# A change to a kernel

A Trainium2 kernel in raw Bass. Each change is traced through the code before it is run; then its result is given, and at the end why.

## The kernel

This version passes the check below. Parts that the changes do not touch are left out, as marked.

~~~python
from contextlib import ExitStack
import numpy as np
import concourse.bass as bass
from concourse import mybir
F32 = mybir.dt.float32
BF16 = mybir.dt.bfloat16
F16 = mybir.dt.float16
I32 = mybir.dt.int32
F8 = mybir.dt.float8e4
FR = mybir.dt.float32r
U8 = mybir.dt.uint8
ALU = mybir.AluOpType
ACT = mybir.ActivationFunctionType
AX = mybir.AxisListType
P = 128
D = 128
DQ = 64
H = 8
EA = 16
HID = 64
GT = 4
GE = GT * P
# ... lines 23 to 26 left out
ROW = D + 2 * H
# ... lines 28 to 40 left out
    def sem(name):
        if name not in held:
            held[name] = ctx.enter_context(nc.semaphore(name))
        return held[name]
# ... lines 45 to 63 left out
def program(nc, a, out):
# ... lines 65 to 73 left out
    parts = {kind: nc.dram_tensor(f"parts_{kind}", [2 * EA, G * GE], F32, kind="Internal").ap()
             for kind in ("sh", "ea")}
# ... lines 76 to 107 left out
        sem = semaphores(nc, whole)
# ... lines 109 to 126 left out
        def sb(name, shape, dt=F32):
            return ctx.enter_context(nc.sbuf_tensor("c_" + name, shape, dt))
        dst = sb("dst", [P, TILES], I32)
        later = sb("later", [P, TILES], I32)
        same = sb("same", [P, TILES])
# ... lines 132 to 157 left out
def build_by_lists(nc, sem, a, T, flag, value, same_row, ident, dinv, first_edge, last_edge, has_edges, NB, NP, G):
    LO = NP // HI
# ... lines 160 to 174 left out
    with ExitStack() as ctx:
        def sb(name, shape, kind=F32):
            return ctx.enter_context(nc.sbuf_tensor("lists_" + name, shape, kind))
# ... lines 178 to 199 left out
        rows = [sb(f"rows{s}", [P, 2, GE], I32) for s in range(2)]
# ... lines 201 to 221 left out
        rows_ps = [ctx.enter_context(nc.psum_tensor(f"lists_rows_ps{r}", [P, 2, 512], F32)) for r in range(3)]
        turn_ps = [ctx.enter_context(nc.psum_tensor(f"lists_turn_ps{s}", [P, 512], F32)) for s in range(2)]
# ... lines 224 to 270 left out
        def _(act):
            def body():
# ... lines 273 to 284 left out
                def count_inside(m, par):
                    sign(rows[m % 2][:, par, :], GE, below, of_pair[m][par])
# ... lines 287 to 313 left out
        def _(pool):
            def body():
# ... lines 316 to 325 left out
                for m in range(M + 1):
                    if m < M:
                        pool.wait_ge(row_ready, m + 1)
                        for par, b in enumerate(of_pair[m]):
                            nc.gpsimd.indirect_dma_start(
                                rows[m % 2][:, par, :], None, a["dst"].rearrange("o (g e) -> (o g) e", e=GE),
# ... lines 332 to 343 left out
        def _(dve):
            def body():
# ... lines 346 to 350 left out
                def find_row(m):
                    at = slice(2 * m, 2 * m + len(of_pair[m]))
# ... lines 353 to 356 left out
                def find_start(m):
                    at = slice(2 * m, 2 * m + len(of_pair[m]))
# ... lines 359 to 460 left out
        def _(pe):
            def body():
# ... lines 463 to 470 left out
                def multiply(m, j):
# ... lines 472 to 475 left out
                    for i in range(BATCH):
# ... lines 477 to 480 left out
                        mm = nc.tensor.matmul(rows_ps[t % 3][:, side, col * LO:(col + 1) * LO],
# ... lines 482 to 484 left out
                        if at == TILE - 1 and i < BATCH - 1:
                            mm.then_inc(tiled, 1)
                        elif i == BATCH - 1:
                            mm.then_inc(hot_used, 1)
# ... lines 489 to 495 left out
def build_adjacency(nc, sem, a, T_flat, dt, parts, flag, value, q_first, same_row, ident, dinv, first_edge, last_edge,
# ... lines 497 to 506 left out
    with ExitStack() as ctx:
        def sb(name, shape, kind=F32):
            return ctx.enter_context(nc.sbuf_tensor(tag + name, shape, kind))
# ... lines 510 to 541 left out
        e_part = [sb(f"e_part{n}", [P, 2, CUT], FR) for n in range(2)]
# ... lines 543 to 551 left out
        before = sb("before", [P, NB])
# ... lines 553 to 564 left out
        deg_ps = ctx.enter_context(nc.psum_tensor(tag + "deg_ps", [P, 512], F32))
# ... lines 566 to 597 left out
        def _(sp):
            def body():
# ... lines 600 to 608 left out
                flat = {kind: a[f"{kind}_t"].rearrange("f e -> (f e)").rearrange("(p c) -> p c", p=P)
                        for kind in ("sh", "ea")}
# ... lines 611 to 615 left out
                def load_keys(k, s):
# ... lines 617 to 620 left out
                    if s == 0:
# ... lines 622 to 624 left out
                        for n, kind in enumerate(("sh", "ea")):
# ... lines 626 to 628 left out
                both_keys(slice(0, WE), 0)
            where(nc, sp, flag, value, body)
        @block.scalar
        def _(act):
            def body():
# ... lines 634 to 651 left out
                def stored(kind, row):
                    rows = parts[kind][row * EA:(row + 1) * EA, :]
                    return rows.rearrange("f e -> (f e)").rearrange("(p c) -> p c", p=P)
                STORES = [[(n, kind, part_n)] for part_n in range(2) for n, kind in enumerate(("sh", "ea"))]
# ... lines 656 to 830 left out
        def _(pe):
            def body():
# ... lines 833 to 835 left out
                def match(k, s):
# ... lines 837 to 847 left out
                    for j in range(WT):
                        mm = nc.tensor.matmul(deg_ps[:, 0:NB], one_lo[s][:, j, :], one_hi[s][:, j, :],
                                              start=False, stop=False, skip_group_check=True)
                    mm.then_inc(onehot_used, 1)
# ... lines 852 to 859 left out
def propagate(nc, sem, a, T, flag, value, parts, q_first, ident, dinv, x_res, feats, by_block, NB, halves, G):
    RING = 5
    WIDE_RING = 3
# ... lines 863 to 878 left out
    with ExitStack() as ctx:
        def sb(name, shape, dt=F32):
            return ctx.enter_context(nc.sbuf_tensor(name, shape, dt))
        ring = [sb(f"t_ring{r}", [P, WIDE], U8) for r in range(RING)]
        wide = [sb(f"t_wide{r}", [P, WIDE], FR) for r in range(WIDE_RING)]
        U = [sb(f"scaled{p}", [P, NB, D], FR) for p in range(2)]
# ... lines 885 to 889 left out
        e_part = [[sb(f"e_part{n}_{s}", [P, 2, CUT], FR) for s in range(2)] for n in range(2)]
        zeros_q = sb("hop_zeros_q", [P, DQ])
        acc = [ctx.enter_context(nc.psum_tensor(f"acc{c}", [P, 512], F32)) for c in range(7)]
# ... lines 893 to 939 left out
        def _(sp):
            def body():
                sp.dma_start(x_res[:], by_block(a["x_s"])).then_inc(x_in, 16)
                sp.wait_ge(zeros_set, 1)
                for m in range(TOTAL):
# ... lines 945 to 952 left out
                    if n is not None:
                        if n >= 2:
                            sp.wait_ge(e_taken, n - 1)
                        for kind_n, kind in enumerate(("sh", "ea")):
# ... lines 957 to 959 left out
                    if n is not None:
                        sp.wait_ge(e_cast, n + 1)
                        sp.wait_ge(e_taken, n + 1)
                        for part in range(2):
                            for kind_n, kind in enumerate(("sh", "ea")):
                                rows = flat(parts[kind][part * EA:(part + 1) * EA, :])
                                sp.dma_start(rows[:, n * CUT:(n + 1) * CUT],
# ... lines 967 to 974 left out
        def _(pe):
            def body():
# ... lines 977 to 987 left out
                for m in range(TOTAL):
                    k, half, b = place(m)
                    if quad_at(m) is not None:
# ... lines 991 to 996 left out
                    for p in range(2):
                        for c, (lo, n) in enumerate(chunks[half]):
# ... lines 999 to 1003 left out
                            mm = nc.tensor.matmul(acc[c][:, 0:n], U[p][:, b, :], wide[m % WIDE_RING][:, lo:lo + n],
                                                  start=(b == 0 and p == 0), stop=(b == NB - 1 and p == 1),
                                                  skip_group_check=True)
                            if b == NB - 1 and p == 1 and c < len(chunks[half]) - 1:
                                mm.then_inc(acc_done, 1)
                    mm.then_inc(t_used, 1)
# ... lines 1010 to 1025 left out
        def _(act):
            def body():
                def widen(m):
# ... lines 1029 to 1031 left out
                    at = slice(SHARE, widened(m))
# ... lines 1033 to 1039 left out
                for m in range(-AHEAD, TOTAL):
# ... lines 1041 to 1051 left out
                    if own_at(m) is not None:
                        round_up(own_at(m) + 1, own_at(m))
                    if quad_at(m) is not None and quad_at(m)[0] < HOPS - 1:
# ... lines 1055 to 1057 left out
                    if n is not None:
# ... lines 1059 to 1070 left out
        def _(dve):
            def body():
# ... lines 1073 to 1120 left out
                for m in range(-AHEAD, TOTAL):
# ... lines 1122 to 1132 left out
                    if left[0] is not None:
                        remainder(*left[0])
                        left[0] = None
                    if own_at(m) is not None:
# ... lines 1137 to 1141 left out
                    if quad_at(m) is not None:
# ... lines 1143 to 1150 left out
                    if n is not None:
# ... lines 1152 to 1160 left out
def propagate_full(nc, sem, a, T, flag, value, in_order, ident, dinv, x_res, feats, by_block, NB, halves):
    STEPS = 2 * NB
    RING = max(r for r in range(1, 8) if STEPS % r == 0)
# ... lines 1164 to 1170 left out
    with ExitStack() as ctx:
        def sb(name, shape, dt=F32):
            return ctx.enter_context(nc.sbuf_tensor("full_" + name, shape, dt))
        ring = [sb(f"t_ring{r}", [P, WIDE]) for r in range(RING)]
        U = sb("scaled", [P, NB, D])
# ... lines 1176 to 1178 left out
        acc = [ctx.enter_context(nc.psum_tensor(f"full_acc{c}", [P, 512], F32)) for c in range(7)]
# ... lines 1180 to 1221 left out
        def _(pe):
            def body():
                def hop(k):
                    pe.wait_ge(u_ready, k + 1)
                    for half in range(2):
# ... lines 1227 to 1230 left out
                        for b in range(NB):
                            m = half * NB + b
                            pe.wait_ge(t_in[m % RING], 16 * (k * TURNS + m // RING + 1))
                            for c, (lo, n) in enumerate(chunks[half]):
                                mm = nc.tensor.matmul(acc[c][:, 0:n], U[:, b, :], ring[m % RING][:, lo:lo + n],
                                                      start=(b == 0), stop=(b == NB - 1))
                                if b == NB - 1 and c < len(chunks[half]) - 1:
                                    mm.then_inc(acc_done, 1)
                            mm.then_inc(t_used, 1)
# ... lines 1240 to 1322 left out
def first_layer(nc, a, whole_sem, spent, NB, ident, x_res, feats, dinv, x1_table, q_out, q_place, q_table, G):
    Q = [(b, min(4, NB - b)) for b in range(0, NB, 4)]
    NQ = len(Q)
    with ExitStack() as ctx:
        def sb(name, shape, dt=F32):
            return ctx.enter_context(nc.sbuf_tensor(f"l0_{name}", shape, dt))
# ... lines 1329 to 1332 left out
        def sem(name):
            held = ctx.enter_context(nc.semaphore(f"l0_{name}"))
            spent.append(held.num)
            return held
# ... lines 1337 to 1414 left out
        def _(pe):
# ... lines 1416 to 1421 left out
            def multiply(q):
# ... lines 1423 to 1425 left out
                for j in range(Q[q][1]):
                    mm = nc.tensor.matmul(y_ps[q % 2][:, j * D:(j + 1) * D], f_t[q % 2][:, j, :], w[:], start=True, stop=True)
                mm.then_inc(multiplied, 1)
# ... lines 1429 to 1435 left out
            def queries(q):
# ... lines 1437 to 1441 left out
                for j in range(Q[q][1]):
                    mm = nc.tensor.matmul(q_ps[q % 2][:, j * DQ:(j + 1) * DQ], x_t[q % 2][:, j, :], wqd[:],
                                          start=True, stop=True)
                mm.then_inc(q_done, 1)
# ... lines 1446 to 1540 left out
def node_layer(nc, whole_sem, spent, tag, NB, N, ident, x_res, feats, weight, bias, out, a, q_out, q_place, q_table, G):
    with ExitStack() as ctx:
        def sb(name, shape, dt=F32):
            return ctx.enter_context(nc.sbuf_tensor(f"{tag}_{name}", shape, dt))
# ... lines 1545 to 1548 left out
        def sem(name):
            held = ctx.enter_context(nc.semaphore(f"{tag}_{name}"))
            spent.append(held.num)
            return held
        with_q = q_out is not None
# ... lines 1554 to 1566 left out
        if bias is not None:
# ... lines 1568 to 1581 left out
        if bias is not None:
# ... lines 1583 to 1618 left out
        def on(i, lag):
            return not isinstance(i, int) or 0 <= i - lag < NB
        def later(b):
            return not isinstance(b, int) or b >= 2
        n_w = 16 * (1 + (bias is not None) + (1 + H) * with_q)
        @block.sync
        def _(sp):
            sp.dma_start(w[:], weight).then_inc(w_in, 16)
            if bias is not None:
# ... lines 1628 to 1653 left out
        def _(pool):
# ... lines 1655 to 1657 left out
            def step(b, s):
                if not on(b, 0):
# ... lines 1660 to 1678 left out
        def _(pe):
# ... lines 1680 to 1702 left out
            def step(i, s):
                if on(i, 0):
                    turn(i, s)
                if on(i, 1):
                    multiply(i - 1, 1 - s)
                if with_q and on(i, 2):
                    turn_x(i - 2, s)
                if with_q and on(i, 3):
# ... lines 1711 to 1713 left out
        def _(act):
# ... lines 1715 to 1735 left out
            def step(i, s):
                if on(i, 0):
                    copy_f(i, s)
                if on(i, 1):
                    root(i - 1, 1 - s)
                if with_q and on(i, 2):
                    copy_x(i - 2, s)
                if with_q and on(i, 3):
# ... lines 1744 to 1746 left out
        def _(dve):
            if bias is not None:
# ... lines 1749 to 1776 left out
            def step(i, s):
                if on(i, 1):
                    measure(i - 1, 1 - s)
                if on(i, 2):
# ... lines 1781 to 1789 left out
        def sb(name, shape, dt=F32):
            return ctx.enter_context(nc.sbuf_tensor(f"s_{name}", shape, dt))
# ... lines 1792 to 1797 left out
        same = sb("same", [P, B, P])
# ... lines 1799 to 1923 left out
            nc.vector.tensor_scalar(src_low[:], src_raw[:], P - 1, None, ALU.bitwise_and).then_inc(src_set, 1)
            nc.vector.tensor_scalar(src_high[:], src_raw[:], 7, None, ALU.logical_shift_right).then_inc(src_set, 1)
            dve.wait_ge(src_set, 2)
            nc.vector.scalar_tensor_tensor(out=src_s[:], in0=src_low[:], scalar=float(NB), in1=src_high[:],
                                           op0=ALU.mult, op1=ALU.add).then_inc(src_set, 1)
            dve.wait_ge(src_set, 3)
def edge_attention(nc, a, whole_sem, spent, parts, x1_table, src_ix, q_first, same_row, neg_table, keep_table, sums_table, ident,
                   fpos, G):
    N = G // 2
    BATCH = 4
    before = list(spent)
    spent.clear()
    NBATCH = -(-N // BATCH)
    LAG = 7
    VR = 8
    XR = 3
    K = 2 * GT
    with ExitStack() as ctx:
        def sb(name, shape, dt=F32):
            return ctx.enter_context(nc.sbuf_tensor(f"e_{name}", shape, dt))
        def pair(name, shape, dt=F32):
            return [sb(f"{name}{s}", shape, dt) for s in range(2)]
        def sem(name):
            held = ctx.enter_context(nc.semaphore(f"e_{name}"))
            spent.append(held.num)
            return held
        def sems(name):
            return [sem(f"{name}0"), sem(f"{name}1")]
        w_all_f = sb("w_all_f", [4 * EA, 4 * D])
# ... lines 1953 to 1958 stand in the diff
        w2k = sb("w2k", [2 * HID, DQ])
        w2v = sb("w2v", [2 * HID, D])
        ones = sb("ones", [P, 2 * H])
        by_head = sb("by_head", [P, 2 * H])
        head_sum = sb("head_sum", [P, BATCH, 8 * H])
        iota_i = sb("iota_i", [P, P], I32)
        iota = sb("iota", [P, P])
        x_rows = [sb(f"x_rows{s}", [P, K, D]) for s in range(XR)]
        q_rows = pair("q_rows", [P, GT, 2, DQ])
        sh = pair("sh", [P, GE], FR)
        ea = pair("ea", [P, GE], FR)
        same = pair("same", [P, GE])
        x_t = pair("x_t", [P, 2, GE])
        q_t = pair("q_t", [P, GE])
        x_gk = pair("x_gk", [P, 2, GE])
        x_gv = sb("x_gv", [P, VR, 2, GE])
        hid_k = pair("hid_k", [P, GE])
        hid_v = sb("hid_v", [P, VR, GE])
        rkq = sb("rkq", [P, GE])
        prod = pair("prod", [P, GE])
        neg = pair("neg", [P, 2 * P + 1])
        keep = pair("keep", [P, 2 * P + 1])
        top = sb("top", [P, 2 * P])
        most = sb("most", [P, 2 * P])
        drop = sb("drop", [P, 2 * P])
        weight = sb("weight", [P, 2 * P])
        lsum = sb("lsum", [P, 2 * P])
        w_t = pair("w_t", [P, BATCH * K * H])
        ml_t = pair("ml_t", [P, BATCH * K * 2 * H])
        lw = sb("lw", [P, K * H, D // H])
        weighted = pair("weighted", [P, K, D])
        spot = pair("spot", [P, K, P])
        out_rows = pair("out_rows", [P, K, ROW])
        turn_ps = ctx.enter_context(nc.psum_tensor("e_turn_ps", [P, 2, GE], F32))
        ring_ps = [ctx.enter_context(nc.psum_tensor(f"e_ring_ps{s}", [P, 2, GE], F32)) for s in range(2)]
        q_ps = ctx.enter_context(nc.psum_tensor("e_q_ps", [P, GE], F32))
        score_ps = ctx.enter_context(nc.psum_tensor("e_score_ps", [P, 2 * P], F32))
        w_in = sem("w_in")
# ... lines 1997 to 2002 stand in the diff
        sh_in = sems("sh_in")
        ea_in = sems("ea_in")
        q_in = sems("q_in")
        same_in = sems("same_in")
        flag_in = sems("flag_in")
        stored = sems("stored")
        p_xt, p_gk, p_gv, p_hid, p_q = sem("p_xt"), sem("p_gk"), sem("p_gv"), sem("p_hid"), sem("p_q")
        p_lk, p_rk, p_score = sem("p_lk"), sem("p_rk"), sem("p_score")
        p_lv, p_rv, p_seg, p_wt = sem("p_lv"), sem("p_rv"), sem("p_seg"), sem("p_wt")
        a_xt, a_hid, a_exp, a_wt, a_out, a_rows = (sem("a_xt"), sem("a_hid"), sem("a_exp"), sem("a_wt"), sem("a_out"),
                                                   sem("a_rows"))
        v_gk, v_gv, v_q, v_rkq, v_prod = sem("v_gk"), sem("v_gv"), sem("v_q"), sem("v_rkq"), sem("v_prod")
        v_spot, v_lw, v_weighted = sem("v_spot"), sem("v_lw"), sem("v_weighted")
        v_top, v_most, v_drop, v_lsum = sem("v_top"), sem("v_most"), sem("v_drop"), sem("v_lsum")
        block = ctx.enter_context(nc.Block())
        n_w = 16 * 12
        def group(i, g):
            return g * N + i
        def on(i):
            return 0 <= i < N
        def chain_at(i):
            n, p = divmod(i - BATCH, BATCH)
            return n if p == 0 and 0 <= n < NBATCH else None
        def scored_by(n):
            return min((n + 1) * BATCH, N)
        ITERATIONS = range(-1, N + LAG + 1)
        @block.sync
        def _(sp):
            clear_spent(sp, before)
# ... lines 2032 to 2048 left out
            def load(i):
                s = i % 2
                cols = [slice(group(i, g) * GE, (group(i, g) + 1) * GE) for g in range(2)]
                if i >= 2:
                    sp.wait_ge(p_gv, i - 1)
                for g in range(2):
                    sp.dma_start(sh[s][g * 64:(g + 1) * 64, :].bitcast(F32),
                                 parts["sh"][:, cols[g]].unsqueeze(1).to_broadcast([2 * EA, 2, GE])).then_inc(sh_in[s], 16)
# ... lines 2057 to 2068 left out
                    sp.dma_start(same[s][g * 64:(g + 1) * 64, :],
                                 same_row[:, cols[g]].to_broadcast([64, GE])).then_inc(same_in[s], 16)
            def load_flags(n):
                s = n % 2
                rows = slice(n * 2 * K, (n + 1) * 2 * K)
                if n >= 2:
                    sp.wait_ge(v_most, n - 1)
                    sp.wait_ge(v_lsum, n - 1)
                for dst, table in ((neg, neg_table), (keep, keep_table)):
                    sp.dma_start(dst[s][:, 0:2 * P],
                                 table[rows, :].unsqueeze(1).to_broadcast([2 * K, H, 2 * P])).then_inc(flag_in[s], 16)
            def store(j):
                sp.wait_ge(a_out, j + 1)
                sp.wait_ge(a_rows, j + 1)
                sp.dma_start(sums_table[j * 2 * GE:(j + 1) * 2 * GE, :].rearrange("(e k) r -> e (k r)", k=K),
                             out_rows[j % 2][:].rearrange("e k r -> e (k r)")).then_inc(stored[j % 2], 16)
            load(0)
            sp.wait_ge(w_cut, 2)
            for n, cut in enumerate((w_hi, w_lo)):
                sp.dma_start(stack[n:P:2, :].bitcast(F32), cut[:].bitcast(F32)).then_inc(stacked, 16)
            load(1)
            for i in ITERATIONS:
                if on(i - LAG - 1):
                    store(i - LAG - 1)
                if i >= 0 and i % BATCH == 0 and i // BATCH < NBATCH:
                    load_flags(i // BATCH)
                if i >= 0 and on(i + 2):
                    load(i + 2)
            for s in range(2):
                sp.wait_ge(stored[s], 16 * len(range(s, N, 2)))
# ... lines 2099 to 2104 stand in the diff
            nc.gpsimd.memset(q_t[1][:, GE - 1:GE], 0.0).then_inc(const, 1)
            for s in range(2):
                nc.gpsimd.memset(neg[s][:, 2 * P:2 * P + 1], -BIG).then_inc(const, 1)
                nc.gpsimd.memset(keep[s][:, 2 * P:2 * P + 1], 0.0).then_inc(const, 1)
            pool.wait_ge(heads, 2)
            nc.gpsimd.affine_select(out=by_head[:], in_=ones[:], compare_op=ALU.is_ge, fill=0.0, base=0,
                                    pattern=[[-(DQ // H), 2 * H]], channel_multiplier=1).then_inc(heads, 1)
            pool.wait_ge(heads, 3)
            for p in range(BATCH):
                nc.gpsimd.affine_select(out=head_sum[:, p, p * 2 * H:(p + 1) * 2 * H], in_=by_head[:],
                                        compare_op=ALU.is_ge, fill=0.0, base=DQ // H - 1,
                                        pattern=[[DQ // H, 2 * H]], channel_multiplier=-1).then_inc(const, 1)
            for i in range(N):
                if i >= XR:
                    pool.wait_ge(p_xt, i - XR + 1)
                for g in range(2):
                    for t in range(GT):
                        at = group(i, g) * GT + t
                        nc.gpsimd.indirect_dma_start(
                            x_rows[i % XR][:, g * GT + t, :], None, x1_table,
                            bass.IndirectOffsetOnAxis(ap=src_ix[:, at:at + 1], axis=0)).then_inc(x_got[i % XR], 16)
        @block.tensor
# ... lines 2127 to 2132 stand in the diff
                return on(i - LAG) if n in (2, 3) else on(i)
            def ring_bank(m):
                before = m - 2
                while before >= 0 and not exists(before):
                    before -= 2
                if before >= 0:
                    i, n = divmod(before, 5)
                    if n == 0:
                        pe.wait_ge(v_gk, i + 1)
                    elif n == 1:
                        pe.wait_ge(v_gv, i + 1)
                    elif n == 2:
                        pe.wait_ge(v_lw, i - LAG + 1)
                    elif n == 3:
                        pe.wait_ge(v_weighted, i - LAG + 1)
                    else:
                        pe.wait_ge(v_prod, i + 1)
                return ring_ps[m % 2]
            def spread_out(j, i):
                pe.wait_ge(v_weighted, j + 1)
# ... lines 2153 to 2160 stand in the diff
                mm.then_inc(p_seg, 1)
            def turn_weights(n, i):
                pe.wait_ge(a_exp, n + 1)
                pe.wait_ge(v_lsum, n + 1)
                if i < N:
                    pe.wait_ge(a_hid, i + 1)
                if i - LAG - 1 >= 0:
                    pe.wait_ge(a_out, i - LAG)
                if n >= 1:
                    pe.wait_ge(a_wt, 3 * n)
                for c, src in enumerate((weight, most, lsum)):
                    for v in range(2):
                        at = c % 2 * 2 * P + v * P
                        tr = nc.tensor.transpose(turn_ps[:, c // 2, at:at + P], src[:, v * P:(v + 1) * P], ident[:])
                tr.then_inc(p_wt, 1)
            def scores(i):
                n, p = divmod(i, BATCH)
                pe.wait_ge(v_prod, i + 1)
                if p == 0 and n >= 1:
                    pe.wait_ge(v_drop, n)
                by_half = prod[i % 2][:].rearrange("r (v u e) -> r u v e", v=2, u=2)
                for u in range(2):
                    mm = nc.tensor.matmul(
                        score_ps[u * 64:(u + 1) * 64, :].rearrange("r (v e) -> r v e", v=2),
                        head_sum[:, p, :], by_half[:, u, :, :], start=(p == 0),
                        stop=(p == BATCH - 1 or i == N - 1), skip_group_check=True)
                mm.then_inc(p_score, 1)
            def keys_and_radial(i):
                s = i % 2
                pe.wait_ge(v_gk, i + 1)
                pe.wait_ge(a_hid, i + 1)
                bank = ring_bank(5 * i + 4)
                for g in range(2):
                    mm = nc.tensor.matmul(bank[g * 64:(g + 1) * 64, 1, :], w2k[g * 64:(g + 1) * 64, :],
                                          hid_k[s][g * 64:(g + 1) * 64, :], start=True, stop=True)
                mm.then_inc(p_rk, 1)
                for g in range(2):
                    mm = nc.tensor.matmul(bank[g * 64:(g + 1) * 64, 0, :], wlin_k[:], x_gk[s][:, g, :],
                                          start=True, stop=True)
                mm.then_inc(p_lk, 1)
            def values(i, j):
                bank = ring_bank(5 * i + 2)
                for k in range(K):
                    at = slice(k % GT * P, (k % GT + 1) * P)
                    mm = nc.tensor.matmul(bank[:, k // GT, at], x_gv[:, j % VR, k // GT, at], wlin_v[:],
                                          start=True, stop=True)
                mm.then_inc(p_lv, 1)
            def radial_values(i, j):
                bank = ring_bank(5 * i + 3)
                for t in range(GT):
                    at = slice(t * P, (t + 1) * P)
                    for g in range(2):
                        rows = slice(g * 64, (g + 1) * 64)
                        mm = nc.tensor.matmul(bank[:, g, at], hid_v[rows, j % VR, at], w2v[rows, :],
                                              start=True, stop=True)
                mm.then_inc(p_rv, 1)
            def turn_x(r, i):
                pe.wait_ge(x_got[r % XR], 16 * K * (r // XR + 1))
                if r >= 1:
# ... lines 2220 to 2227 stand in the diff
                tr.then_inc(p_xt, 1)
            def hidden(r):
                s = r % 2
                pe.wait_ge(ea_in[s], 32 * (r // 2 + 1))
                pe.wait_ge(a_xt, r + 1)
                for n in range(2):
                    mm = nc.tensor.matmul(turn_ps[:, n, :], stack[:, (2 + n) * D:(3 + n) * D], ea[s][:],
                                          start=True, stop=True)
                mm.then_inc(p_hid, 1)
            def turn_q(r):
                s = r % 2
                pe.wait_ge(q_in[s], 32 * (r // 2 + 1))
                if r >= 1:
                    pe.wait_ge(v_q, r)
                for t in range(GT):
                    tr = nc.tensor.transpose(q_ps[:, t * P:(t + 1) * P], q_rows[s][:, t, :, :].rearrange("p g q -> p (g q)"), ident[:])
                tr.then_inc(p_q, 1)
            def gates(r, n, done):
                s = r % 2
# ... lines 2247 to 2262 stand in the diff
                    turn_x(i + 1, i)
                if on(j):
                    radial_values(i, j)
                if on(i + 1):
# ... lines 2267 to 2272 stand in the diff
                if on(j):
                    spread_out(j, i)
                if on(i + 1):
                    gates(i + 1, 1, p_gv)
        @block.scalar
        def _(act):
            act.wait_ge(w_in, n_w)
            nc.scalar.copy(w_hi[:], w_all_f[:]).then_inc(w_cut, 1)
            def keep_rows(j):
                n, p = divmod(j, BATCH)
                act.wait_ge(p_seg, j + 1)
                if j >= 2:
                    act.wait_ge(stored[j % 2], 16 * (j // 2))
                nc.scalar.copy(out_rows[j % 2][:, :, 0:D].rearrange("e (g t) d -> e g t d", g=2),
                               turn_ps[:].rearrange("e g (t d) -> e g t d", d=D)).then_inc(a_out, 1)
                act.wait_ge(a_wt, 3 * n + 3)
                nc.scalar.copy(out_rows[j % 2][:, :, D:ROW],
                               ml_t[n % 2][:, p * K * 2 * H:(p + 1) * K * 2 * H].rearrange("e (k c) -> e k c", k=K)
                               ).then_inc(a_rows, 1)
            def keep_weights(n):
                act.wait_ge(p_wt, n + 1)
                if n >= 2:
                    act.wait_ge(v_lw, BATCH * (n - 1))
                    act.wait_ge(a_rows, BATCH * (n - 1))
                by_tile = ml_t[n % 2][:].rearrange("e (pg t c) -> e t pg c", t=GT, c=2 * H)
                for c, into in enumerate((w_t[n % 2][:].rearrange("e (pg t h) -> e t pg h", t=GT, h=H),
                                          by_tile[:, :, :, 0:H], by_tile[:, :, :, H:2 * H])):
                    at = c % 2 * 2 * P
                    nc.scalar.copy(into, turn_ps[:, c // 2, at:at + 2 * P].rearrange("e (t pg h) -> e t pg h", t=GT, h=H)
                                   ).then_inc(a_wt, 1)
            def keep_x(r):
                act.wait_ge(p_xt, r + 1)
                if r >= 2:
                    act.wait_ge(v_gv, r - 1)
                nc.scalar.copy(x_t[r % 2][:], turn_ps[:]).then_inc(a_xt, 1)
            def keep_hidden(r):
                act.wait_ge(p_hid, r + 1)
                if r >= 2:
                    act.wait_ge(p_rk, r - 1)
                nc.scalar.activation(hid_k[r % 2][:], turn_ps[:, 0, :], ACT.Relu, bias=b1[0][:, 0:1])
                if r >= VR:
                    act.wait_ge(p_rv, r - VR + 1)
                nc.scalar.activation(hid_v[:, r % VR, :], turn_ps[:, 1, :], ACT.Relu,
                                     bias=b1[1][:, 0:1]).then_inc(a_hid, 1)
# ... lines 2317 to 2329 stand in the diff
                    nc.scalar.activation(weight[:], drop[:], ACT.Exp).then_inc(a_exp, 1)
        @block.vector
        def _(dve):
            dve.wait_ge(w_cut, 1)
            nc.vector.tensor_tensor(w_lo[:], w_all_f[:], w_hi[:].bitcast(F32), ALU.subtract).then_inc(w_cut, 1)
# ... lines 2335 to 2340 stand in the diff
                if i >= 2:
                    dve.wait_ge(p_lk, i - 1)
                nc.vector.tensor_tensor(x_gk[i % 2][:], ring_ps[(5 * i) % 2][:], x_t[i % 2][:], ALU.mult).then_inc(v_gk, 1)
            def gate_values(i):
                dve.wait_ge(p_gv, i + 1)
                if i >= VR:
                    dve.wait_ge(p_lv, i - VR + 1)
                nc.vector.tensor_tensor(x_gv[:, i % VR, :, :], ring_ps[(5 * i + 1) % 2][:], x_t[i % 2][:],
                                        ALU.mult).then_inc(v_gv, 1)
            def find_spots(j):
                if j >= 2:
                    dve.wait_ge(p_seg, j - 1)
                nc.vector.tensor_tensor(spot[j % 2][:], iota[:].unsqueeze(1).to_broadcast([P, K, P]),
                                        fpos[:, j * K:(j + 1) * K].unsqueeze(2).to_broadcast([P, K, P]),
                                        ALU.is_equal).then_inc(v_spot, 1)
            def weigh(i, j):
                n, p = divmod(j, BATCH)
                dve.wait_ge(p_lv, j + 1)
                dve.wait_ge(a_wt, 3 * n + 3)
                if j >= 1:
                    dve.wait_ge(v_weighted, j)
                nc.vector.tensor_tensor(lw[:], ring_ps[(5 * i + 2) % 2][:].rearrange("e g (th c) -> e (g th) c", c=D // H),
                                        w_t[n % 2][:, p * K * H:(p + 1) * K * H].unsqueeze(2).to_broadcast([P, K * H, D // H]),
                                        ALU.mult).then_inc(v_lw, 1)
            def finish_values(i, j):
                dve.wait_ge(p_rv, j + 1)
                dve.wait_ge(v_lw, j + 1)
                if j >= 2:
                    dve.wait_ge(p_seg, j - 1)
                nc.vector.tensor_tensor(weighted[j % 2][:].rearrange("e k d -> e (k d)"),
                                        ring_ps[(5 * i + 3) % 2][:].rearrange("e g c -> e (g c)"),
                                        lw[:].rearrange("e k c -> e (k c)"), ALU.mult).then_inc(v_weighted, 1)
            def spread_queries(i):
                s = i % 2
                dve.wait_ge(p_q, i + 1)
                dve.wait_ge(same_in[s], 32 * (i // 2 + 1))
                if i >= 2:
                    dve.wait_ge(v_rkq, i - 1)
                if i >= 1:
                    dve.wait_ge(v_q, i)
                nc.vector.tensor_tensor_scan(out=q_t[s][:], data0=same[s][:], data1=q_ps[:],
                                             initial=q_t[1 - s][:, GE - 1:GE], op0=ALU.mult, op1=ALU.add).then_inc(v_q, 1)
            def keys(i):
                s = i % 2
                bank = ring_ps[(5 * i + 4) % 2]
                dve.wait_ge(p_rk, i + 1)
                dve.wait_ge(v_q, i + 1)
                if i >= 1:
                    dve.wait_ge(v_prod, i)
                nc.vector.tensor_tensor(rkq[:], bank[:, 1, :], q_t[s][:], ALU.mult).then_inc(v_rkq, 1)
                dve.wait_ge(p_lk, i + 1)
                dve.wait_ge(v_rkq, i + 1)
# ... lines 2393 to 2399 stand in the diff
                if n >= 1:
# ... lines 2401 to 2406 stand in the diff
                nc.vector.tensor_tensor_scan(out=most[:, ::-1], data0=neg[s][:, 2 * P:0:-1], data1=top[:, ::-1],
                                             initial=-BIG, op0=ALU.add, op1=ALU.max).then_inc(v_most, 1)
                dve.wait_ge(v_most, n + 1)
                if n >= 1:
                    dve.wait_ge(a_exp, n)
                nc.vector.tensor_tensor(drop[:], score_ps[:], most[:], ALU.subtract).then_inc(v_drop, 1)
            def add_weights(n):
                s = n % 2
                dve.wait_ge(a_exp, n + 1)
                if n >= 1:
                    dve.wait_ge(p_wt, n)
                nc.vector.tensor_tensor_scan(out=lsum[:, ::-1], data0=keep[s][:, 2 * P:0:-1], data1=weight[:, ::-1],
                                             initial=0.0, op0=ALU.mult, op1=ALU.add).then_inc(v_lsum, 1)
            for i in ITERATIONS:
                j = i - LAG
                if on(i):
                    gate_keys(i)
                if on(j):
                    find_spots(j)
                if on(i):
                    gate_values(i)
# ... lines 2428 to 2441 stand in the diff
    TILES = G * GT
    K = 2 * GT
    HALF = N // 2
    B = next_table.shape[0] // P
    W = B * P
    PART = HALF * GT
    with ExitStack() as ctx:
        def sb(name, shape, dt=F32):
            return ctx.enter_context(nc.sbuf_tensor(f"o_{name}", shape, dt))
        def sem(name):
            return ctx.enter_context(nc.semaphore(f"o_{name}"))
        rows = sb("rows", [P, NB, ROW])
        more = sb("more", [P, NB, ROW])
        heads = sb("heads", [P, 2, K, ROW])
        start = sb("start", [P, TILES], I32)
        later = sb("later", [P, TILES], I32)
        link = sb("link", [P, TILES + 1])
        apart = sb("apart", [H, TILES + 1])
        sums = sb("sums", [P, W])
        top = sb("top", [H, TILES])
        drop = sb("drop", [H, TILES])
        most = sb("most", [H, W])
        dens = sb("dens", [H, TILES])
        run_dens = sb("run_dens", [H, W])
        ones = sb("ones", [H, D])
        spread = sb("spread", [H, D])
        next_rows = sb("next_rows", [P, B, ROW])
        peak = sb("peak", [P, NB, H])
        fall = [sb(f"fall{n}", [P, NB, H]) for n in range(2)]
# ... lines 2471 to 2505 left out
        def _(pool):
# ... lines 2507 to 2517 left out
            for b in range(NB):
                nc.gpsimd.indirect_dma_start(
                    rows[:, b, :], None, sums_table,
# ... lines 2521 to 2583 left out
        def _(dve):
# ... lines 2585 to 2608 left out
            for n in range(4):
                dve.wait_ge(spread_done, n + 1)
                at = slice(n * PART, (n + 1) * PART)
# ... lines 2612 to 2626 left out
            chain(nc.vector.tensor_tensor(peak[:], rows[:, :, D:D + H], more[:, :, D:D + H], ALU.max))
            chain(nc.vector.tensor_tensor(fall[0][:], rows[:, :, D:D + H], peak[:], ALU.subtract))
            chain(nc.vector.tensor_tensor(fall[1][:], more[:, :, D:D + H], peak[:], ALU.subtract))
            for n, src in enumerate((rows, more)):
# ... lines 2631 to 2636 left out
            for n, src in enumerate((rows, more)):
                chain(nc.vector.tensor_tensor(scale[n][:], scale[n][:], inverse[:], ALU.mult))
                chain(nc.vector.tensor_tensor(by_head(src), by_head(src), of_head(scale[n]), ALU.mult))
            chain(nc.vector.tensor_tensor(feats[:], rows[:, :, 0:D], more[:, :, 0:D], ALU.add))
_OUT = ((6250, 128), "float32")
def kernel(**inputs):
# ... lines 2643 to 2648 left out
    def rows(v, n):
# ... lines 2650 to 2659 left out
    def padded_to(t, n):
        return np.concatenate([t, np.stack([np.zeros(t.shape[1:], np.int32)] * (n - t.shape[0]))]) if n > t.shape[0] else t
# ... lines 2662 to 2669 left out
    arrays = {
        "x": rows(v["x"], np_rows),
        "x_s": rows(v["x"], np_rows).reshape(-1, P, D).transpose(1, 0, 2).reshape(np_rows, D),
# ... lines 2673 to 2675 left out
        "pairs": np.concatenate([np.stack([src, dst], axis=1), np.full((SLOTS, 2), n_nodes, np.int32)]),
# ... lines 2677 to 2683 left out
        "ea_t": rows(v["edge_attr_16"], padded).T, "sh_t": rows(v["edge_attr_16_n2"], padded).T,
# ... lines 2685 to 2701 left out
~~~

## The check

Each version is built for the chip and then run in the instruction-level simulator with its race detector on. The run must end, and the outputs must be finite and agree with the reference within bounds. A version can fail by a data race, a semaphore race, a deadlock, NaN or inf, wrong values, a read of memory that it has not written, or a refusal by the build. The simulator fills memory that was never written with NaN and refuses most reads of bytes that still belong to an earlier tile. The race detector takes semaphore waits and drains, with what follows from them, as order. Queue order serves between TensorE's matmuls and transposes, except in the row-tile case below; on another engine it does not order a compute instruction's write after an earlier compute instruction's read, whatever the distance. It also counts as data races, when nothing orders them, two engines on one PSUM bank and 32-partition quadrant, reads included; two matmuls from different row tiles of one tiling mode into one bank and quadrant; and two Pool instructions in which different Q7 cores both read or both write the same 16 partitions, the cores being counted from each operand's start partition. A wait on an engine's compute instruction covers its earlier compute instructions. Most reads of SBUF or PSUM bytes last written under another tensor's name are refused, padding included.

## Change 1, to the kernel above

~~~diff
--- before.py
+++ after.py
@@ -1953,6 +1953,8 @@
         w_hi = sb("w_hi", [4 * EA, 4 * D], FR)
         w_lo = sb("w_lo", [4 * EA, 4 * D], FR)
         stack = sb("stack", [P, 4 * D], FR)
+        gate_w = sb("gate_w", [P, 2, 2 * D], FR)
+        of_group = sb("of_group", [P, 2])
         wlin_k = sb("wlin_k", [D, DQ])
         wlin_v = sb("wlin_v", [D, D])
         b1 = [sb(f"b1_{n}", [2 * HID, 1]) for n in range(2)]
@@ -1997,6 +1999,8 @@
         w_clear = sem("w_clear")
         w_cut = sem("w_cut")
         stacked = sem("stacked")
+        group_set = sem("group_set")
+        gates_set = sem("gates_set")
         const = sem("const")
         heads = sem("heads")
         x_got = [whole_sem(f"x_got{s}") for s in range(XR)]
@@ -2099,6 +2103,9 @@
         @block.gpsimd
         def _(pool):
             nc.gpsimd.memset(w_all_f[:], 0.0).then_inc(w_clear, 1)
+            for g in range(2):
+                nc.gpsimd.memset(of_group[g * 64:(g + 1) * 64, g:g + 1], 1.0).then_inc(group_set, 1)
+                nc.gpsimd.memset(of_group[(1 - g) * 64:(2 - g) * 64, g:g + 1], 0.0).then_inc(group_set, 1)
             nc.gpsimd.iota(iota_i[:], [[1, P]], base=0, channel_multiplier=0).then_inc(const, 1)
             nc.gpsimd.memset(ones[:], 1.0).then_inc(heads, 1)
             nc.gpsimd.memset(head_sum[:], 0.0).then_inc(heads, 1)
@@ -2127,6 +2134,7 @@
         def _(pe):
             pe.wait_ge(w_in, n_w)
             pe.wait_ge(stacked, 32)
+            pe.wait_ge(gates_set, 2)
             pe.wait_ge(const, 10)
             def exists(m):
                 i, n = divmod(m, 5)
@@ -2153,8 +2161,8 @@
                 pe.wait_ge(a_hid, min(i + 2, N))
                 if j >= 1:
                     pe.wait_ge(a_out, j)
-                if chain_at(i - 2) is not None:
-                    pe.wait_ge(a_wt, 3 * chain_at(i - 2) + 3)
+                if chain_at(i - 3) is not None:
+                    pe.wait_ge(a_wt, 3 * chain_at(i - 3) + 3)
                 for k in range(K):
                     mm = nc.tensor.matmul(turn_ps[:, k // GT, k % GT * P:(k % GT + 1) * P], spot[j % 2][:, k, :],
                                           weighted[j % 2][:, k, :], start=True, stop=True)
@@ -2220,8 +2228,8 @@
                     pe.wait_ge(a_hid, r)
                 if i - LAG - 1 >= 0:
                     pe.wait_ge(a_out, i - LAG)
-                if chain_at(i - 2) is not None:
-                    pe.wait_ge(a_wt, 3 * chain_at(i - 2) + 3)
+                if chain_at(i - 3) is not None:
+                    pe.wait_ge(a_wt, 3 * chain_at(i - 3) + 3)
                 for k in range(K):
                     tr = nc.tensor.transpose(turn_ps[:, k // GT, k % GT * P:(k % GT + 1) * P], x_rows[r % XR][:, k, :],
                                              ident[:])
@@ -2247,16 +2255,13 @@
                 pe.wait_ge(sh_in[s], 32 * (r // 2 + 1))
                 bank = ring_bank(5 * r + n)
                 for g in range(2):
-                    rows = slice(g * 64, (g + 1) * 64)
-                    mm = nc.tensor.matmul(bank[:, g, :], stack[rows, n * D:(n + 1) * D], sh[s][rows, :],
+                    mm = nc.tensor.matmul(bank[:, g, :], gate_w[:, g, n * D:(n + 1) * D], sh[s][:],
                                           start=True, stop=True)
                 mm.then_inc(done, 1)
             for i in ITERATIONS:
                 j = i - LAG
-                if on(i - 1):
-                    scores(i - 1)
-                if chain_at(i - 2) is not None:
-                    turn_weights(chain_at(i - 2), i)
+                if chain_at(i - 3) is not None:
+                    turn_weights(chain_at(i - 3), i)
                 if on(j):
                     values(i, j)
                 if on(i + 1):
@@ -2267,6 +2272,8 @@
                     hidden(i + 1)
                 if on(i):
                     keys_and_radial(i)
+                if on(i - 1):
+                    scores(i - 1)
                 if on(i + 1):
                     turn_q(i + 1)
                     gates(i + 1, 0, p_gk)
@@ -2317,13 +2324,13 @@
             for i in ITERATIONS:
                 if on(i - LAG - 1):
                     keep_rows(i - LAG - 1)
-                if chain_at(i - 2) is not None:
-                    keep_weights(chain_at(i - 2))
+                if chain_at(i - 3) is not None:
+                    keep_weights(chain_at(i - 3))
                 if on(i + 1):
                     keep_x(i + 1)
                     keep_hidden(i + 1)
-                if chain_at(i) is not None:
-                    n = chain_at(i)
+                if chain_at(i - 1) is not None:
+                    n = chain_at(i - 1)
                     act.wait_ge(v_drop, n + 1)
                     if n >= 1:
                         act.wait_ge(p_wt, n)
@@ -2335,6 +2342,11 @@
             dve.wait_ge(const, 10)
             nc.vector.tensor_copy(iota[:], iota_i[:]).then_inc(const, 1)
             dve.wait_ge(const, 11)
+            dve.wait_ge(group_set, 4)
+            dve.wait_ge(stacked, 32)
+            for g in range(2):
+                nc.vector.tensor_scalar(gate_w[:, g, :], stack[:, 0:2 * D].bitcast(F32), of_group[:, g:g + 1], None,
+                                        ALU.mult).then_inc(gates_set, 1)
             def gate_keys(i):
                 dve.wait_ge(p_gk, i + 1)
                 dve.wait_ge(a_xt, i + 1)
@@ -2393,7 +2405,7 @@
                 if i >= 2:
                     dve.wait_ge(p_score, i - 1)
                 nc.vector.tensor_tensor(prod[s][:], bank[:, 0, :], rkq[:], ALU.mult).then_inc(v_prod, 1)
-            def find_most(n):
+            def find_top(n):
                 s = n % 2
                 dve.wait_ge(p_score, scored_by(n))
                 dve.wait_ge(flag_in[s], 32 * (n // 2 + 1))
@@ -2401,6 +2413,8 @@
                     dve.wait_ge(v_most, n)
                 nc.vector.tensor_tensor_scan(out=top[:], data0=neg[s][:, 0:2 * P], data1=score_ps[:], initial=-BIG,
                                              op0=ALU.add, op1=ALU.max).then_inc(v_top, 1)
+            def find_drop(n):
+                s = n % 2
                 dve.wait_ge(v_top, n + 1)
                 if n >= 1:
                     dve.wait_ge(p_wt, n)
@@ -2428,14 +2442,16 @@
                     spread_queries(i)
                 if on(j):
                     weigh(i, j)
-                if chain_at(i) is not None:
-                    find_most(chain_at(i))
                 if chain_at(i - 1) is not None:
-                    add_weights(chain_at(i - 1))
+                    find_drop(chain_at(i - 1))
+                if chain_at(i - 2) is not None:
+                    add_weights(chain_at(i - 2))
                 if on(j):
                     finish_values(i, j)
                 if on(i):
                     keys(i)
+                if chain_at(i) is not None:
+                    find_top(chain_at(i))
 def attention_output(nc, a, whole_sem, spent, sums_table, next_table, x1_table, ident, row_first, row_next, has_edges, x_res, feats,
                      NB, G):
     N = G // 2
~~~

### Trace

1. Hunks in order.
- New SBUF tensors `gate_w` [128, 2, 256] FR and `of_group` [128, 2] F32.
- New semaphores `group_set`, `gates_set`.
- Pool: four memsets of `of_group`, each +1 on `group_set`.
- PE waits `gates_set >= 2`.
- `spread_out` and `turn_x`: the `a_wt` wait moves to `chain_at(i - 3)`.
- `gates`: full 128-row matmul of `gate_w[:, g, ...]` with `sh[s][:]` into `bank[:, g, :]`.
- PE loop: `turn_weights` moves to `chain_at(i - 3)`; `scores(i - 1)` moves after `keys_and_radial(i)`.
- ACT loop: `keep_weights` at `i - 3`, Exp at `i - 1`.
- DVE: two `tensor_scalar` build `gate_w`; `find_most` splits into `find_top` (end of trip 4n+4) and `find_drop` (trip 4n+5); `add_weights` moves to trip 4n+6.

2. Pool memsets. In order: partitions 0-63 column 0, 64-127 column 0, 64-127 column 1, 0-63 column 1. No wait lies between them. Do different Q7 cores write the same 16 partitions? With cores counted from each operand's start partition, memsets 1 and 4 both start at 0 and memsets 2 and 3 both start at 64. Each pair puts the same core on the same 16 partitions. Across the pairs the partitions are disjoint. The neighbours `w_all_f`, `iota_i`, `ones` and `head_sum` are written from partition 0, so partitions 64-127 belong to cores 4-7 there, while memsets 2 and 3 put cores 0-3 on partitions 64-79, 80-95, 96-111 and 112-127. `w_all_f` has 4*EA = 64 partitions and does not reach them.

3. Those neighbours need a closer look. The next instruction, `nc.gpsimd.iota(iota_i[:], ...)`, writes partitions 64-79 with core 4, and memset 3 wrote partitions 64-79 with core 0. No wait separates them; the first Pool wait is `pool.wait_ge(heads, 2)`, after `iota`, `ones` and `head_sum`. The check counts two Pool instructions in which different cores both write the same 16 partitions as a data race. Its wording names partitions, not bytes, and it includes read against read, which shows that the rule is not about data dependence. The tensors differ (`of_group` against `iota_i`), and the printed rule makes no exception for that. The Trainium skill's "GPSIMD Engine Reference" states that consecutive Pool instructions do not hold the cores together; each core moves on once its own share is done. Every earlier Pool compute operand printed here starts at partition 0, so this change is the first in this block to shift the core count. By the stated rule this is an unordered pair on every schedule; only a reading limited to overlapping bytes would clear it.

4. Building `gate_w`. `group_set >= 4` equals the four increments, and `stacked >= 32` equals the two DMAs into `stack`; both are full totals. `stacked` needs `w_cut >= 2`, which DVE raises earlier with `w_lo`, so there is no cycle. Both slices are written before PE passes `gates_set >= 2`. Operands are SBUF at partition 0, and an FR output from DVE matches `w_lo`. For g=0, rows 0-63 hold `stack` times 1 and rows 64-127 hold 0, so the 128-row product equals the old 64-row one when `sh[s]` is finite; `sh_in >= 32 * (r // 2 + 1)` covers both halves. The values are unchanged. Growth is 2 KiB per partition, and the total cannot be formed from the printed lines.

5. New chain timing. `chain_at(x) = n` at x = 4n+4, and j = i - 7. For n=0: `scores(3)` in PE trip 4, `find_top(0)` at the end of DVE trip 4, `find_drop(0)` and Exp in trip 5, `add_weights(0)` in trip 6, `turn_weights(0)` and `keep_weights(0)` in trip 7. `weigh(7, 0)` waits `a_wt >= 3`, met in the same trip. `turn_weights(0, 7)` waits `a_exp >= 1`, `v_lsum >= 1` and `a_hid >= 8`; `keep_hidden(7)` is in ACT trip 6. All are reachable.

6. Is there a cycle through `scores(4)`? It sits in PE trip 5 after `keys_and_radial(5)` and waits `v_drop >= 1`. DVE trip 5 reaches `find_drop(0)` after `gate_keys(5)`, `gate_values(5)` and `spread_queries(5)`, which need `p_gk`, `p_gv` and `p_q` at 6, all from PE trip 4. Middle trip 9, j=2: `weigh(9, 2)` needs `p_lv >= 3` from `values(9, 2)`, issued before `scores(8)`. ACT's Exp in trip 5 follows `keep_hidden(6)`, whose `hidden(6)` precedes `scores(4)`. DVE `keys(5)` waits `p_score >= 4`, from trip 4. None of these loops back.

7. `score_ps`. `find_top(0)` waits `p_score >= 4`. `find_drop(0)` waits `v_top` and `v_most`, then reads the bank. `scores(4)` overwrites only after `v_drop >= 1`, which also covers the earlier read in `find_top(0)`. `top` is rewritten behind `v_most >= n`, `most` behind `p_wt >= n` (PE trip 4n+3, earlier than 4n+5), `drop` behind `a_exp >= n`. The Exp overwrite of `weight` waits `p_wt >= n`, and that transpose waited `v_lsum >= n`. These are ordered.

8. `turn_ps`. In trip 7 `turn_weights` writes; `turn_x(8, 7)` and `spread_out(0, 7)` wait `a_wt >= 3`. In trip 11, `turn_weights(1, 11)` waits `a_out >= 4`, from `keep_rows(3)` at the head of ACT trip 11, before `keep_weights(1)`. The bank is handed over each time.

9. `w_t`, `ml_t`, `prod`, flags. `keep_weights(2)` in trip 15 waits `v_lw >= 4` and `a_rows >= 4`, done by trip 11. `keys(i)` rewrites `prod[s]` behind `p_score >= i - 1`, from PE trip i-1. `load_flags(2)` in SP trip 8 waits `v_lsum >= 1` from DVE trip 6, which needs only loads already issued. These waits hold.

10. `ring_bank` coverage. The moved `scores` waited `v_prod >= i` at the head of the trip. `ring_bank(5i+2)` waits `v_gk`, `5i+3` waits `v_gv`, `5i+4` waits `v_lw` or an earlier user, `5i+5` waits `v_weighted` or `v_gv`, and `5i+6` waits `v_prod >= i + 1`. In tail trips it steps back by two to the last existing user. Each bank has its own wait.

11. Last trips. The value of N is left out. The last chain has 4n <= N-1, so 4n+7 <= N+6, inside `range(-1, N + 8)`. `scores(N - 1)` runs in trip N and `scored_by` caps at N. For trips past N, `turn_weights` skips the `a_hid` wait, and an earlier `spread_out` has already waited `a_hid >= N`. Nothing is cut off.

12. Weighing. The rescheduled chain closes on its semaphores, with no cycle and no change of value. The open item is step 3: memsets starting at partition 64 sit unordered beside Pool writes starting at partition 0, at the very start of the block and on every schedule. If the detector limits the rule to overlapping bytes, the version passes. The two readings are close; by the printed wording the forecast is a data race.

Verdict before the run: it fails with a data race (chance of passing: 47 in 100).

### Result

The version failed with a data race.

~~~text
RaceCondition: Serialization hazard (Pool instruction with Q7 core 0 writing SBUF partitions 64-79 then Pool instruction with Q7 core 4 writing SBUF partitions 64-79): the earlier instruction is Pool instruction #171 and engine Pool is only synchronized with Pool instructions through #167 when the current instruction issues; two Q7 cores both reading, or both writing, the same 16 SBUF partitions at the same time can corrupt data and hang the Pool engine (seen on trn2 hardware). Make the Pool engine wait for the earlier instruction's completion before it issues the current one.
Earlier instruction:
I-30615 :  PL Memset out=[dt.float32@e_of_group_set+129:[[2, 64], [1, 1]]] mode=Const constant=1065353216  update:S[e_group_set]++1
Current instruction:
I-30617 :  PL Iota out=[dt.int32@e_iota_i_set:[[128, 128], [1, 128]]] pattern=[[1, 128]] base=0 channel_multiplier=0  update:S[e_const]++1
~~~

## Trying a fix

Step 3 found it: #171 (offset 129 = 64*2+1) is its memset 3, core 0 on partitions 64-79; `iota_i` is written there by core 4, with Pool synchronized only through #167. One Pool wait for all four memsets must precede `iota`, covering memset 2 too.

~~~diff
--- before.py
+++ after.py
@@ -2107,4 +2107,5 @@
                 nc.gpsimd.memset(of_group[g * 64:(g + 1) * 64, g:g + 1], 1.0).then_inc(group_set, 1)
                 nc.gpsimd.memset(of_group[(1 - g) * 64:(2 - g) * 64, g:g + 1], 0.0).then_inc(group_set, 1)
+            pool.wait_ge(group_set, 4)
             nc.gpsimd.iota(iota_i[:], [[1, P]], base=0, channel_multiplier=0).then_inc(const, 1)
             nc.gpsimd.memset(ones[:], 1.0).then_inc(heads, 1)
~~~

The wait asks for 4, the full total of `group_set`, and depends on nothing but Pool's own memsets, so it cannot deadlock. Every later printed Pool compute operand starts at partition 0, so no second core shift remains. No space or value changes. The remaining risk is a fault in the rescheduled chain that the early race hid; its waits on `score_ps`, `turn_ps` and the ring banks appear to close, so a pass is likely. Chance of passing: 88 in 100.

The patched version passed the check.

The run confirms that the wait cures the fault in the simulator; the patched version was not run on a chip. The count is one more than the pair needs. "One Pool wait for all four memsets must precede `iota`" is too strong: the fourth memset starts at partition 0 and puts the same cores on partitions 0-63 as the iota, so by the check's rule a count of 3 would cover the pair, though it was not run. The patch also orders the fourth memset before the iota; the rest of the change stays.

## Why change 1 failed

The deciding rule comes from the check and the message: cores are counted from an operand's start partition, and two different cores may not write the same 16 partitions unordered, even in different tensors. In the passing kernel every printed Pool compute write in this block started at partition 0, so no core shift could arise, and that protected the iota.

The message reports corruption and hangs on trn2; this kernel was not run on a chip.

The trace in hindsight. Step 3 decided it and named the reported pair. The failing run settles the doubt of steps 3 and 12: the rule is not limited to overlapping bytes, so the check's printed wording deserved more weight than step 12 gave it. Step 3 cited the skill only for what that page states, that consecutive Pool instructions do not hold the cores together; the rule on two writes came from the check. Step 4 left the space total open; the patch changes no space, so its pass shows that the new tensors fit. Step 11's bound on the last trip needs no value of N. The patched version keeps the rescheduling and `gate_w` unchanged, and the check found no second fault in it.

To carry over. When a change adds or moves a Pool compute instruction, count Q7 cores from each operand's start partition and compare it with every Pool compute instruction, earlier or later, that no wait orders against it, on other tensors too; the check refuses two different cores both writing, or both reading, the same 16 partitions with no order between them.
